# A change to a kernel

A Trainium2 kernel in raw Bass. Each change is traced through the code before it is run; then its result is given, and at the end why.

## The inputs

From the reference program:

~~~python
kernel_name = 'mk_lm_tower_d1_tok_ids512_r4_37d9fa'
~~~

The reference program's inputs, by name, type and shape:

~~~text
x: int32 [8, 1024]
L0_tok_emb_2: float32 [25000, 128]
L0_tok_emb_3: float32 [25000, 128]
L0_tok_emb_4: float32 [25000, 128]
L0_tok_proj_w: float32 [128, 384]
L0_tok_proj_b: float32 [128]
L0_attn_dw: float32 [128, 128, 3]
L0_attn_db: float32 [128]
L0_attn_wq_cr: float32 [128, 128]
L0_attn_bq_cr: float32 [128]
L0_attn_wk_cr: float32 [128, 128]
L0_attn_bk_cr: float32 [128]
L0_attn_wv_cr: float32 [128, 128]
L0_attn_bv_cr: float32 [128]
L0_attn_ln_cr_g: float32 [128]
L0_attn_ln_cr_b: float32 [128]
L0_attn_wq_d: float32 [128, 128]
L0_attn_bq_d: float32 [128]
L0_attn_wk_d: float32 [128, 128]
L0_attn_bk_d: float32 [128]
L0_attn_wv_d: float32 [128, 128]
L0_attn_bv_d: float32 [128]
L0_attn_ln_d_g: float32 [128]
L0_attn_ln_d_b: float32 [128]
L0_attn_wq_c: float32 [128, 128]
L0_attn_bq_c: float32 [128]
L0_attn_wk_c: float32 [128, 128]
L0_attn_bk_c: float32 [128]
L0_attn_wv_c: float32 [128, 128]
L0_attn_bv_c: float32 [128]
L0_attn_ln_c_g: float32 [128]
L0_attn_ln_c_b: float32 [128]
L0_attn_temp: float32 []
L0_attn_gw: float32 [3, 384]
L0_attn_gb: float32 [3]
L0_ffn_W_router: float32 [128, 32]
L0_ffn_b_router: float32 [32]
L0_ffn_W_up: float32 [8, 128, 341]
L0_ffn_b_up: float32 [8, 341]
L0_ffn_W_down: float32 [32, 341, 128]
L0_ffn_b_down: float32 [32, 128]
~~~

## The kernel

This version passes the check below. Parts that the changes do not touch are left out, as marked.

~~~python
from contextlib import ExitStack
import concourse.bass as bass
from concourse import mybir
ALU = mybir.AluOpType
ACT = mybir.ActivationFunctionType
AX_X = mybir.AxisListType.X
F32 = mybir.dt.float32
# ... lines 8 to 13 stand in the diff
TOK = B * S
TT = TOK // P
VOCAB = 25000
SD = S // 2
NE, GROUP = 32, 4
NG = NE // GROUP
DFF = 341
FC = 3
FP = (DFF + 1) // FC
TOPK = TOK // NE
HALVES = TOPK // P
LN_EPS = 1e-5
NORM_EPS = 1e-8
SCALE = 1.0 / float(C) ** 0.5
VW = 132
XW = C + NE
BR = 3
UNITS = NT * BR
CHUNKS = P // NE
SEQ_OF_CHUNK = B // CHUNKS
SPLIT = 1152
EARLY = 5
STEP = 7
BITS = 30
WCOL, _at = {}, 0
for _name, _width in (("conv", 3 * C), ("q_cr", C), ("k_cr", C), ("q_d", C), ("k_d", C), ("qk_c", 2 * C),
                      ("v_cr", VW), ("v_d", VW), ("v_c", VW)):
    WCOL[_name] = (_at, _at + _width)
    _at += _width
WSPLIT = _at
for _name, _width in (("v_nat", 3 * C), ("proj", 3 * C), ("router", NE)):
    WCOL[_name] = (_at, _at + _width)
    _at += _width
WALL = _at
COL = dict(db=0, bq_cr=1, bk_cr=2, bq_d=3, bk_d=4, ln_g=5, ln_b=8, bv=11, gw=14)
NCOL = 23
ROW, _at = {}, 0
for _name, _width in (("proj_b", C), ("bqk_c", 2 * C), ("bv", 3 * C), ("ln_g", 3 * C), ("ln_b", 3 * C),
# ... lines 52 to 54 left out
NROW = _at
CON, _at = {}, 0
for _name, _width in (("ident", P), ("same", P), ("upto", P), ("after", P), ("below", P), ("slot", TOPK),
# ... lines 58 to 79 left out
def named(word, b):
    bare = word.rstrip("+-")
    return bare[:-1], b + word.count("+") - word.count("-"), int(bare[-1])
# ... lines 83 to 88 left out
for _b in range(B + 1):
    for _i, _line in enumerate(FIRST if _b == 0 else SECOND if _b == 1 else STEADY):
        for _where, _part in enumerate(_line.split("|")):
# ... lines 92 to 94 left out
AT = {item: k for k, item in enumerate(ITEMS)}
# ... lines 96 to 123 left out
def build_program(nc, x_tok, emb, weights, cols, rows, consts, cand_bits, w_up, b_up, w_down, out):
    table = nc.dram_tensor("token_table", (TOK, XW), F32, kind="Internal").ap()
    with ExitStack() as ctx:
        def sb(name, shape, dt=F32):
            return ctx.enter_context(nc.sbuf_tensor(name, shape, dt))
        def sem(name):
            return ctx.enter_context(nc.semaphore(name))
        attn = ExitStack()
        def asb(name, shape, dt=F32):
            return attn.enter_context(nc.sbuf_tensor(name, shape, dt))
        scores = ctx.enter_context(nc.psum_tensor("scores", [P, 4 * 512], F32))
        turned = ctx.enter_context(nc.psum_tensor("turned", [P, 2 * 512], F32))
        mixed = ctx.enter_context(nc.psum_tensor("mixed", [P, 2 * 512], F32))
# ... lines 137 to 152 left out
        ids = asb("ids", [P, B, NT, 3], I32)
# ... lines 154 to 187 left out
        quot_i = scratch[:, 2 * HW:3 * HW].bitcast(I32).rearrange("p (g c) -> p g c", g=3)
        xw = scratch[:, 3 * HW:3 * HW + P + 3]
        xwi = scratch[:, 3 * HW + P + 3:3 * HW + 2 * (P + 3)].bitcast(I32)
# ... lines 191 to 284 left out
        def shared_bank(j):
            return (turned[:, 512:1024], mixed[:, 512:1024], turned[:, 0:512], mixed[:, 0:512])[j]
# ... lines 287 to 292 left out
        def prob_rows(b, half):
            at = (b % SEQ_OF_CHUNK) * NT + half * 4
            return prob[:].rearrange("p (u c) e -> p c u e", c=CHUNKS)[:, b // SEQ_OF_CHUNK, at:at + 4, :]
        @block.sync
        def _(sp):
            xf = x_tok.rearrange("b (t p) -> (b t) p", p=P)
            sp.wait_ge(setup_g, 1)
            sp.dma_start(xwi[:, 2:P + 2], xf).then_inc(tok_loaded, 16)
            sp.dma_start(xwi[1:TT, 0:2], xf[0:TT - 1, P - 2:P]).then_inc(tok_loaded, 16)
            sp.dma_start(xwi[0:TT - 1, P + 2:P + 3], xf[1:TT, 0:1], allow_slow_non_contiguous=True).then_inc(tok_loaded, 16)
            sp.dma_start(con[:], consts[:, 0:NEAR]).then_inc(loaded, 16)
            sp.dma_start(row[:], rows).then_inc(loaded, 16)
            sp.dma_start(col[:], cols).then_inc(loaded, 16)
            sp.dma_start(w[:], weights).then_inc(loaded, 16)
            for b in range(B):
                for half in range(2):
                    t = b * NT + half * 4
                    sp.wait_ge(h1_ok, t + 4)
                    sp.dma_start(tokens_out[:, t:t + 4, :], h1[:, half * 4:half * 4 + 4, :]).then_inc(h1_stored[half], 16)
                    sp.wait_ge(prob_ok, b * 2 + half + 1)
                    sp.dma_start(table_out[:, t:t + 4, :], trow[:, half * 4:half * 4 + 4, :]).then_inc(row_stored[half], 16)
            for half in range(2):
                sp.wait_ge(h1_stored[half], 16 * B)
                sp.wait_ge(row_stored[half], 16 * B)
        @block.tensor
        def _(pe):
# ... lines 319 to 322 left out
            def setup():
                pe.wait_ge(loaded, 64)
                pe.wait_ge(ids_ready, 1)
                for g in range(3):
                    last = pe.transpose(turned[:, g * TT:(g + 1) * TT],
# ... lines 328 to 376 left out
            def qk_raw_item(s, i, dst):
                pe.wait_ge(item_v, v_done("xT", s, i // 2))
                for j in range(2):
                    at = dst[:, j * 2 * C:(j + 1) * 2 * C]
                    last = product(at, xT_tile(2 * i + j), split("qk_c"))
# ... lines 382 to 406 left out
            def cos_item(which, s, half, dst):
                pe.wait_ge(qk_ready, s * 2 + half + 1)
                for j in range(4):
                    last = pe.transpose(dst[:, j * P:(j + 1) * P], qk_raw[:, half * 4 + j, which * C:(which + 1) * C], ident)
# ... lines 411 to 448 left out
            def score(n):
# ... lines 450 to 459 left out
                for half in range(1 if br == 0 else 2):
                    at = (n % 2) * S + half * 512
                    last = product(scores[:, at:at + 512], lhs, (k_hi[b % 2][br][:, half * 512:(half + 1) * 512],
# ... lines 463 to 512 left out
        def _(dve):
            def setup():
# ... lines 515 to 519 left out
                for i in range(BR):
                    step(dve.tensor_scalar(gate_w[:, 3 * i:3 * i + 3], col[:, COL["gw"] + 3 * i:COL["gw"] + 3 * i + 3],
                                           col[:, COL["ln_g"] + i:COL["ln_g"] + i + 1], None, ALU.mult))
# ... lines 523 to 533 left out
                for name in ("q_cr", "q_d"):
                    dve.tensor_scalar(W(name), W(name), SCALE, None, ALU.mult)
                    last = dve.tensor_scalar(col[:, COL["b" + name]:COL["b" + name] + 1],
                                             col[:, COL["b" + name]:COL["b" + name] + 1], SCALE, None, ALU.mult)
# ... lines 538 to 542 left out
                for i, name in enumerate(("v_cr", "v_d", "v_c")):
# ... lines 544 to 548 left out
                step(dve.tensor_scalar(v_mean[:], v_mean[:], 1.0 / C, None, ALU.mult))
                dve.wait_ge(setup_v, 11)
                for i, name in enumerate(("v_cr", "v_d", "v_c")):
# ... lines 552 to 555 left out
                for i, name in enumerate(("v_cr", "v_d", "v_c")):
# ... lines 557 to 566 left out
            def hashes():
# ... lines 568 to 574 left out
                def modulo(v, quot, quot_i):
                    step(dve.tensor_scalar(quot, v, 1.0 / VOCAB, None, ALU.mult))
                    step(dve.tensor_copy(quot_i, quot))
                    step(dve.tensor_copy(quot, quot_i))
                    step(dve.scalar_tensor_tensor(out=v, in0=quot, scalar=-float(VOCAB), in1=v,
                                                  op0=ALU.mult, op1=ALU.add))
                    step(dve.tensor_scalar(quot, v, 0.0, float(VOCAB), ALU.is_lt, ALU.mult))
                    step(dve.tensor_tensor(v, v, quot, ALU.add))
                    step(dve.tensor_scalar(quot, v, float(VOCAB), -float(VOCAB), ALU.is_ge, ALU.mult))
                    step(dve.tensor_tensor(v, v, quot, ALU.add))
                def longer(g, n):
                    step(dve.scalar_tensor_tensor(out=hashed[:, g, 0:n], in0=(hashed[:, g - 1, 0:n] if g else xw[:, 0:n]),
                                                  scalar=64.0, in1=xw[:, g + 1:g + 1 + n], op0=ALU.mult, op1=ALU.add))
# ... lines 588 to 594 left out
                for g in range(3):
                    last = dve.tensor_copy(ids[:].rearrange("p b t g -> p (b t) g")[:, :, g],
                                           turned[:, g * TT:(g + 1) * TT])
# ... lines 598 to 610 left out
            def token(k, s, t):
# ... lines 612 to 616 left out
                at = h[:, (s % 2) * NT + t, :]
                dve.tensor_tensor(at, item_bank(k)[:, 3 * P:4 * P], R("proj_b"), ALU.add).then_inc(item_v, 1)
                dve.wait_ge(item_v, V_COUNT[k + 1])
                dve.nop(nofuse=True)
                dve.bn_stats(st1[:, t, :], at).then_inc(ln1_stats, 1)
# ... lines 622 to 624 left out
            def cos_scale(s):
# ... lines 626 to 628 left out
                dve.tensor_scalar(inv_norm[:, 0:2 * NT:2], inv_norm[:, 0:2 * NT:2], inv_temp[:, 0:1], None,
                                  ALU.mult).then_inc(norm_v, 1)
                dve.wait_ge(norm_v, s * 2 + 2)
                for half in range(2):
                    part_qk = qk_raw[:, half * 4:half * 4 + 4, :].rearrange("p t (w c) -> p (t w) c", c=C)
                    dve.tensor_tensor(part_qk, part_qk, inv_norm[:, half * 8:half * 8 + 8].unsqueeze(2).to_broadcast([P, 8, C]),
                                      ALU.mult).then_inc(qk_ready, 1)
# ... lines 636 to 646 left out
            def route_probs(s, half):
# ... lines 648 to 653 left out
                dve.tensor_tensor(trow[:, half * 4:half * 4 + 4, C:XW], r_exp, r_inv[:].unsqueeze(2).to_broadcast([P, 4, NE]),
                                  ALU.mult).then_inc(prob_ok, 1)
                last = dve.tensor_tensor(prob_rows(s, half), r_exp, r_inv[:].unsqueeze(2).to_broadcast([P, 4, NE]), ALU.mult)
                last.then_inc(route_v, 1)
            def evict(k):
                name, s, j = ITEMS[k]
                at = slice(j * 512, j * 512 + 512)
# ... lines 661 to 666 left out
                elif name in ("q_cr", "q_d"):
                    br = ("q_cr", "q_d").index(name)
                    low_bias(k, q_lo[br][:, at], col[:, COL["b" + name]:COL["b" + name] + 1], q_hi[br][:, at])
                elif name in ("k_cr", "k_d"):
                    br = ("k_cr", "k_d").index(name)
                    low_bias(k, k_lo[s % 2][br][:, at], col[:, COL["b" + name]:COL["b" + name] + 1], k_hi[s % 2][br][:, at])
                elif name == "q_c":
                    low(k, q_lo[2][:, at], q_hi[2][:, at])
                elif name == "k_c":
                    low(k, k_lo[s % 2][2][:, at], k_hi[s % 2][2][:, at])
# ... lines 677 to 706 left out
            def tile_gate_logits(n):
                m = n % 2
                dve.wait_ge(rstd_ok, n + 1)
                dve.tensor_tensor(logit9[:, m, :, 0:BR], o[:, n % 4, :, C:C + 3].rearrange("p i g -> p g i"),
                                  rstd[:, m, :].unsqueeze(1).to_broadcast([P, 3, BR]), ALU.mult).then_inc(logit_c, 1)
# ... lines 712 to 715 left out
            def tile_gate(n):
# ... lines 717 to 720 left out
                dve.scalar_tensor_tensor(out=gate_r[:, m, :], in0=gate_e[:, m, :], scalar=gate_inv[:, m:m + 1],
                                         in1=rstd[:, m, :], op0=ALU.mult, op1=ALU.mult).then_inc(gate_r_ok, 1)
                dve.tensor_scalar(gate[:, m, :], gate_e[:, m, :], gate_inv[:, m:m + 1], None, ALU.mult).then_inc(scale_ok, 1)
# ... lines 724 to 726 left out
                for br in range(BR):
                    last = dve.scalar_tensor_tensor(out=u[:, m, br, :], in0=o[:, n % 4, br, 0:C],
                                                    scalar=gate_r[:, m, br:br + 1], in1=R("ln_g")[:, br * C:(br + 1) * C],
                                                    op0=ALU.mult, op1=ALU.mult)
# ... lines 731 to 768 left out
        def _(act):
            def high(k, dst, bias=0.0):
                act.wait_ge(item_full, k + 1)
                act.activation(dst, item_bank(k), ACT.Identity, bias=bias).then_inc(item_a, 1)
            def gram_copy(k, t):
                act.wait_ge(item_full, k + 1)
                src, dst = item_bank(k)[:, 0:3 * P].rearrange("p (g t) -> p g t", t=P), gramT_of(t)
                for g0, g1, at in (((0, 2, slice(1, P)), (2, 3, slice(2, P))) if t == 0 else
                                   ((0, 1, slice(0, P)), (1, 3, slice(0, P - 1))) if t == NT - 1 else
                                   ((0, 3, slice(0, P)),)):
                    last = act.activation(dst[:, g0:g1, at], src[:, g0:g1, at], ACT.Identity)
                last.then_inc(item_a, 1)
            def norm_squares(s, i):
                act.wait_ge(item_v, v_done("qk_raw", s, i))
                for t in (2 * i, 2 * i + 1):
                    for which in range(2):
                        last = act.activation(square[:, t, which * C:(which + 1) * C], qk_raw[:, t, which * C:(which + 1) * C],
                                              ACT.Square, accum_out=norm[:, 2 * t + which:2 * t + which + 1])
                    last.then_inc(sq_ready, 1)
            def evict(k):
                name, s, j = ITEMS[k]
                at = slice(j * 512, j * 512 + 512)
# ... lines 791 to 796 left out
                elif name in ("q_cr", "q_d"):
                    high(k, q_hi[("q_cr", "q_d").index(name)][:, at], col[:, COL["b" + name]:COL["b" + name] + 1])
                elif name in ("k_cr", "k_d"):
                    high(k, k_hi[s % 2][("k_cr", "k_d").index(name)][:, at], col[:, COL["b" + name]:COL["b" + name] + 1])
                elif name == "q_c":
                    high(k, q_hi[2][:, at])
                elif name == "k_c":
                    high(k, k_hi[s % 2][2][:, at])
# ... lines 805 to 824 left out
            def keep_turned(n, half):
# ... lines 826 to 829 left out
                act.activation(pT[:, n % 2, half * 512:half * 512 + 512], shared_bank(TURNED_ON[n, half]), ACT.Identity).then_inc(pT_ok, 1)
            def normalise(s, half):
                act.wait_ge(ln1_rstd, s * 2 + half + 1)
                for t in range(half * 4, half * 4 + 4):
                    act.activation(xn[:, t, :], h[:, (s % 2) * NT + t, :], ACT.Identity, bias=shift1[:, t:t + 1],
                                   scale=rstd1[:, t:t + 1]).then_inc(x_ready, 1)
            def tile_x2(n):
# ... lines 837 to 840 left out
                act.activation(trow[:, t, 0:C], h1[:, t, :], ACT.Identity, bias=shift2[:, m:m + 1],
                               scale=rstd2[:, m:m + 1]).then_inc(x2_ok, 1)
# ... lines 843 to 878 left out
        def _(pool):
            def gathers(s, t):
# ... lines 881 to 884 left out
                for g in range(3):
                    pool.indirect_dma_start(gram[:, t % 4, g, :], None, emb[g],
                                            bass.IndirectOffsetOnAxis(ap=ids[:, s, t, g:g + 1], axis=0)
                                            ).then_inc(gathered[t % 4], 16)
            def token_rstd(s, half):
# ... lines 890 to 893 left out
                pool.tensor_scalar(move, mv1[:, half * 4:half * 4 + 4, 0], -1.0, None, ALU.mult)
# ... lines 895 to 898 left out
                pool.tensor_tensor(move, move, part, ALU.mult).then_inc(ln1_rstd, 1)
# ... lines 900 to 905 left out
            def tile_rstd(n):
# ... lines 907 to 909 left out
                pool.tensor_tensor(sum_sq[:, m, :], s, s, ALU.mult).then_inc(rstd_g, 1)
                pool.wait_ge(rstd_g, n * 3 + 1)
                pool.nop(nofuse=True)
                pool.tensor_scalar(var_eps[:, m, :], sum_sq[:, m, :], LN_EPS, None, ALU.mult).then_inc(rstd_g, 1)
# ... lines 914 to 918 left out
            def tile_sum(n):
                m, t, b = n % 2, n % NT, n // NT
                pool.wait_ge(scale_ok, n + 1)
                pool.tensor_tensor(zb[:, m, :, :], R("ln_b").rearrange("p (i c) -> p i c", c=C),
                                   gate[:, m, :].unsqueeze(2).to_broadcast([P, BR, C]), ALU.mult).then_inc(z_g, 1)
# ... lines 924 to 934 left out
            def tile_rstd2(n):
# ... lines 936 to 939 left out
                pool.tensor_scalar(shift2[:, m:m + 1], mv2[:, m, 0:1], -1.0, None, ALU.mult)
# ... lines 941 to 944 left out
                pool.tensor_tensor(shift2[:, m:m + 1], shift2[:, m:m + 1], rstd2[:, m:m + 1], ALU.mult).then_inc(rstd2_ok, 1)
# ... lines 946 to 961 left out
                    token_rstd(0, 0)
            token_rstd(0, 1)
            cos_norm(0)
            for s in (2, 3):
                for k in items_at(s):
                    if ITEMS[k][0] == "gram":
                        gathers(*ITEMS[k][1:])
            for s in range(N + TAIL):
                if s % BR == 2 and 0 <= s - 8 < N:
                    tile_sum((s - 8) // BR)
                if s % BR == 2 and 0 <= s - 5 < N:
                    tile_rstd((s - 5) // BR)
                if s % BR == 1 and 0 <= s - 10 < N:
                    tile_rstd2((s - 10) // BR)
                for k in items_at(s + 2):
                    name, seq, j = ITEMS[k]
                    if name == "xT":
                        token_rstd(seq, j)
                    if name == "k_c" and j == 0:
                        cos_norm(seq)
                for k in items_at(s + 4):
                    name, seq, j = ITEMS[k]
                    if name == "gram" and j < NT:
                        gathers(seq, j)
        first_part.__exit__(None, None, None)
        attn.close()
        experts(nc, ctx, consts, con, prob, ones_row, scores, turned, mixed, table, cand_bits, w_up, b_up, w_down, out)
def experts(nc, ctx, consts, con, prob, ones_row, scores, turned, mixed, table, cand_bits, w_up, b_up, w_down, out):
    CT = TT // CHUNKS
    RW = P + 2
    def sb(name, shape, dt=F32):
        return ctx.enter_context(nc.sbuf_tensor(name, shape, dt))
    def sem(name):
        return ctx.enter_context(nc.semaphore(name))
    far = sb("far", [P, NCON - NEAR])
    far_in = sem("far_in")
    def K(name):
# ... lines 999 to 1016 stand in the diff
    upto_bf = sb("upto_bf", [P, P], BF16)
    after_bf = sb("after_bf", [P, P], BF16)
    below_bf = sb("below_bf", [P, P], BF16)
    slot_bf = sb("slot_bf", [P, TOPK], BF16)
    over = sb("over", [P, TT, NE], BF16)
    tie = sb("tie", [P, TT, NE], BF16)
    tie_in = sb("tie_in", [P, TT, NE], BF16)
    n_over = sb("n_over", [P, NE])
    room = sb("room", [P, NE])
    tie_tile = sb("tie_tile", [P, NE, TT + 1])
    keep = sb("keep", [P, NE, TT + 1])
    tie_before = sb("tie_before", [P, NE, TT + 1])
    tie_rank = sb("tie_rank", [P, TT, NE])
    chosen = sb("chosen", [P, TT + 1, NE], BF16)
    ranks = sb("ranks", [TT, NE, RW], BF16)
    before = sb("before", [TT, NE])
    reached = sb("reached", [TT, NE, TOPK], BF16)
    less = sb("less", [P, NE * HALVES, P], BF16)
    n_less = sb("n_less", [P, NE * HALVES])
    tile_no = sb("tile_no", [P, NE * HALVES])
    slot_f = sb("slot_f", [P, NE * HALVES])
    slots = sb("slots", [P, NE * HALVES], I32)
    EB, XB = GROUP, 8
    AHEAD = 3
    warm = sb("warm", [FP, 1])
    bup = sb("bup", [FP, NG * FC])
    wu = sb("wu", [P, 2, DFF])
    wd = sb("wd", [FP, EB, FC, C])
    xg = sb("xg", [P, XB, HALVES, XW])
    xT = sb("xT", [P, 2, TOPK])
# ... lines 1047 to 1053 stand in the diff
    made_g = sem("made_g")
    odd_ok = sem("odd_ok")
# ... lines 1056 to 1063 stand in the diff
    masks = sem("masks")
    sums_t = sem("sums_t")
    pick_v = sem("pick_v")
    chosen_ok = sem("chosen_ok")
    rank_t = sem("rank_t")
    rank_a = sem("rank_a")
    before_t = sem("before_t")
    before_v = sem("before_v")
    reached_ok = sem("reached_ok")
    row_t = sem("row_t")
    row_v = sem("row_v")
    row_a = sem("row_a")
    slots_v = sem("slots_v")
    slots_ok = sem("slots_ok")
    bup_in = sem("bup_in")
    wu_in = [sem(f"wu_in{j}") for j in range(2)]
    wd_in = [sem(f"wd_in{j}") for j in range(EB)]
    x_in = [sem(f"x_in{j}") for j in range(XB)]
    xt_t = sem("xt_t")
    xt_v = sem("xt_v")
    up_t = sem("up_t")
    hid_a = sem("hid_a")
    down_t = sem("down_t")
    y_v = sem("y_v")
    added = sem("added")
    ones_set = sem("ones_set")
    rows_out = out.rearrange("b s c -> (b s) c")
    def lap(e, buffers):
        return (e // buffers + 1) * 16
    def slot_bank(k):
        k = k % 8
        return (scores[:, k * 512:(k + 1) * 512] if k < 4 else turned[:, (k - 4) * 512:(k - 3) * 512] if k < 6
                else mixed[:, (k - 6) * 512:(k - 5) * 512])
    CUTS = (0, 3, 9, 18, NE)
    def chunk(e):
        return next(n for n, end in enumerate(CUTS[1:]) if e < end)
    row_banks = [(half, e0, min(3, NE - e0)) for e0 in range(0, NE, 3) for half in range(HALVES)]
    block = ctx.enter_context(nc.Block())
# ... lines 1102 to 1108 stand in the diff
            if g >= 2:
                sp.wait_ge(up_t, (g - 1) * GROUP)
            sp.dma_start(wu[:, g % 2, :], w_up[g, :, :]).then_inc(wu_in[g % 2], 16)
        def load_down(e):
            if e >= EB:
                sp.wait_ge(down_t, e - EB + 1)
            sp.dma_start(wd[:, e % EB, :, :], w_down[e, :, :].rearrange("(c p) h -> p c h", p=FP)).then_inc(wd_in[e % EB], 16)
        for e in range(NE):
            if e % GROUP == 0:
                load_up(e // GROUP)
            load_down(e)
    @block.tensor
    def _(pe):
        for u in range(CT):
# ... lines 1123 to 1141 stand in the diff
        pe.wait_ge(made_g, 1)
        pe.wait_ge(masks, 1)
        for q in range(4):
            last = pe.matmul(turned[:, 0:512], ones_bf[:], over[:, q * 16:(q + 1) * 16, :], start=(q == 0), stop=(q == 3))
        last.then_inc(sums_t, 1)
        pe.wait_ge(masks, 2)
        pe.wait_ge(prob_copied, 4)
        for q in range(4):
            last = pe.matmul(scores[:, q * 512:(q + 1) * 512], ones_bf[:], tie[:, q * 16:(q + 1) * 16, :],
                             start=True, stop=True)
        last.then_inc(sums_t, 1)
        pe.wait_ge(pick_v, 1)
        for q in range(4):
            last = pe.matmul(slot_bank(4 + q), upto_bf[:], tie[:, q * 16:(q + 1) * 16, :], start=True, stop=True)
        last.then_inc(sums_t, 1)
        pe.wait_ge(chosen_ok, 1)
        for e in range(NE):
            dst = slot_bank(e // 4)[0:TT, (e % 4) * P:(e % 4 + 1) * P]
            pe.matmul(dst, chosen[:, 1:TT + 1, e], upto_bf[:], start=True, stop=False)
            last = pe.matmul(dst, chosen[:, 0:TT, e], after_bf[:], start=False, stop=True)
            if e % 4 == 3:
                last.then_inc(rank_t, 1)
        pe.wait_ge(rank_a, 8)
        pe.matmul(scores[0:TT, 0:NE], below_bf[0:TT, 0:TT], ranks[:, :, P - 1], start=True, stop=True).then_inc(before_t, 1)
        pe.wait_ge(before_v, 1)
        for n, (half, e0, m) in enumerate(row_banks):
            pe.wait_ge(reached_ok, min(e0 + m, NE))
            if n >= 8:
                pe.wait_ge((row_v, row_a)[half], (n - 8) // 2 + 1)
            for i in range(m):
                last = pe.matmul(slot_bank(n)[:, i * RW:(i + 1) * RW], reached[:, e0 + i, half * P:(half + 1) * P],
                                 ranks[:, e0 + i, :], start=True, stop=True)
            last.then_inc(row_t, 1)
        pe.wait_ge(row_v, len(row_banks) // 2)
        pe.wait_ge(row_a, len(row_banks) // 2)
        def turn(e):
            pe.wait_ge(x_in[e % XB], HALVES * lap(e, XB))
# ... lines 1179 to 1182 left out
                                    xg[:, e % XB, half, 0:C], ident)
            last.then_inc(xt_t, 1)
        def up_bank(e):
            return scores[:, 1024:2048] if e % 2 == 0 else turned[:]
        def up(e):
            g = e // GROUP
            if e % GROUP == 0:
                pe.wait_ge(wu_in[g % 2], lap(g, 2))
            pe.wait_ge(xt_v, e + 1)
            if e >= 2:
                pe.wait_ge(hid_a, e - 1)
            for c in range(FC):
                n = FP if c < FC - 1 else FP - 1
                last = pe.matmul(up_bank(e)[0:n, c * TOPK:(c + 1) * TOPK], wu[:, g % 2, c * FP:c * FP + n],
                                 xT[:, e % 2, :], start=True, stop=True)
            last.then_inc(up_t, 1)
        def down(e):
            pe.wait_ge(wd_in[e % EB], lap(e, EB))
            pe.wait_ge(hid_a, e + 1)
            if e >= 2:
                pe.wait_ge(y_v, e - 1)
            for half in range(HALVES):
                for c in range(FC):
                    last = pe.matmul(mixed[:, (e % 2) * 512 + half * C:(e % 2) * 512 + (half + 1) * C],
                                     hid[:, e % 2, c, half * P:(half + 1) * P], wd[:, e % EB, c, :],
                                     start=(c == 0), stop=(c == FC - 1))
            last.then_inc(down_t, 1)
        pe.wait_ge(ones_set, 2)
        turn(0)
        up(0)
        turn(1)
        for e in range(NE):
            if e + 1 < NE:
                up(e + 1)
            down(e)
            if e + 2 < NE:
                turn(e + 2)
    @block.vector
    def _(dve):
        dve.memset(cand[:], 1 << (BITS - 1)).then_inc(cand_ok, 1)
        dve.wait_ge(bits_in, 32)
        dve.wait_ge(far_in, 16)
# ... lines 1225 to 1249 stand in the diff
        dve.wait_ge(thr_t, 1)
        dve.tensor_copy(thr[:], turned[:, 512:512 + NE]).then_inc(thr_v, 1)
        dve.wait_ge(thr_v, 2)
        everywhere = thr[:].unsqueeze(1).to_broadcast([P, CT, NE])
        for mask, op in ((over, ALU.is_gt), (tie, ALU.is_equal)):
            for c in range(CHUNKS):
                last = dve.tensor_tensor(mask[:, c * CT:(c + 1) * CT, :], prob[:, c:TT:CHUNKS, :], everywhere, op)
            last.then_inc(masks, 1)
        dve.wait_ge(sums_t, 1)
        dve.tensor_reduce(n_over[:], turned[:, 0:512].rearrange("p (t e) -> p e t", e=NE), AX_X, ALU.add).then_inc(pick_v, 1)
        dve.wait_ge(sums_t, 2)
        for q in range(4):
            last = dve.tensor_copy(tie_tile[:, :, 1 + q * 16:17 + q * 16],
                                   scores[:, q * 512:(q + 1) * 512].rearrange("p (t e) -> p e t", e=NE))
        last.then_inc(pick_v, 1)
        dve.wait_ge(pick_v, 2)
        dve.tensor_scalar(room[:], n_over[:], -1.0, float(TOPK), ALU.mult, ALU.add)
        dve.tensor_tensor_scan(tie_before[:].rearrange("p e t -> p (e t)"), keep[:].rearrange("p e t -> p (e t)"),
                               tie_tile[:].rearrange("p e t -> p (e t)"), 0.0, ALU.mult, ALU.add).then_inc(pick_v, 1)
        dve.wait_ge(pick_v, 3)
        dve.wait_ge(sums_t, 3)
        for n, part in enumerate((turned, mixed)):
            last = dve.tensor_tensor(tie_rank[:, n * 32:(n + 1) * 32, :], part[:].rearrange("p (t e) -> p t e", e=NE),
                                     tie_before[:].rearrange("p e t -> p t e")[:, n * 32:(n + 1) * 32, :], ALU.add)
        last.then_inc(pick_v, 1)
        dve.wait_ge(pick_v, 4)
        dve.tensor_tensor(tie_in[:], tie_rank[:], room[:].unsqueeze(1).to_broadcast([P, TT, NE]),
                          ALU.is_le).then_inc(pick_v, 1)
        dve.wait_ge(pick_v, 5)
        dve.tensor_tensor(tie_in[:], tie_in[:], tie[:], ALU.mult).then_inc(pick_v, 1)
        dve.wait_ge(pick_v, 6)
        dve.tensor_tensor(chosen[:, 1:TT + 1, :], tie_in[:], over[:], ALU.add).then_inc(chosen_ok, 1)
        dve.wait_ge(before_t, 1)
        dve.tensor_copy(before[:], scores[0:TT, 0:NE]).then_inc(before_v, 1)
        dve.wait_ge(before_v, 1)
        def reach(e0, e1):
            for e in range(e0, min(e1, NE)):
                dve.tensor_scalar(reached[:, e, :], slot_bf[0:TT, :], before[:, e:e + 1], None,
                                  ALU.is_gt).then_inc(reached_ok, 1)
        def finish_slots(n):
# ... lines 1290 to 1293 left out
            dve.tensor_scalar(second, second, 0.5, P / 2.0, ALU.mult, ALU.add)
            at = slice(e0 * HALVES, e1 * HALVES)
            dve.tensor_scalar(slot_f[:, at], tile_no[:, at], float(P), -float(P), ALU.mult, ALU.add).then_inc(slots_v, 1)
            dve.wait_ge(slots_v, n + 1)
            dve.tensor_tensor(slots[:, at], slot_f[:, at], n_less[:, at], ALU.add).then_inc(slots_ok, 1)
        reach(0, 9)
        for n, (half, e0, m) in enumerate(row_banks):
            if half == 0:
                dve.wait_ge(row_t, n + 1)
                for i in range(m):
                    k = (e0 + i) * HALVES + half
                    dve.tensor_scalar(less[:, k, :], slot_bank(n)[:, i * RW:i * RW + P],
                                      K("slotcol")[:, half:half + 1], None, ALU.is_lt, ALU.add, accum_out=n_less[:, k:k + 1])
                at = slice(e0 * HALVES + half, (e0 + m - 1) * HALVES + half + 1, HALVES)
                dve.tensor_copy(tile_no[:, at], slot_bank(n)[:, 0:m * RW].rearrange("p (i r) -> p i r", r=RW)[:, :, P]
                                ).then_inc(row_v, 1)
                reach(e0 + 9, e0 + 12)
                if e0 in CUTS[1:]:
                    finish_slots(CUTS.index(e0) - 1)
        finish_slots(len(CUTS) - 2)
        def copy_x(e):
            dve.wait_ge(xt_t, e + 1)
            if e >= 2:
                dve.wait_ge(up_t, e - 1)
            dve.tensor_copy(xT[:, e % 2, :], scores[:, (e % 2) * 512:(e % 2) * 512 + TOPK]).then_inc(xt_v, 1)
        def weigh(e):
            dve.wait_ge(down_t, e + 1)
            if e >= EB:
                dve.wait_ge(added, (e - (EB - 1)) * 32)
            for half in range(HALVES):
                last = dve.tensor_scalar(yw[:, e % EB, half, :],
                                         mixed[:, (e % 2) * 512 + half * C:(e % 2) * 512 + (half + 1) * C],
                                         xg[:, e % XB, half, C + e:C + e + 1], None, ALU.mult)
            last.then_inc(y_v, 1)
        copy_x(0)
        copy_x(1)
        for e in range(NE):
            weigh(e)
            if e + 2 < NE:
# ... lines 1333 to 1339 stand in the diff
                           ACT.Identity).then_inc(prob_copied, 1)
        act.wait_ge(odd_ok, 1)
        with act.Fori(0, BITS - 1) as k:
            act.wait_ge(cand_ok, k + 1)
            act.activation(below_a[:], odd[:], ACT.Sign, bias=cand[:].bitcast(F32), scale=-1.0,
                           accum_out=count_a[:]).then_inc(counted_a, 1)
        act.wait_ge(far_in, 16)
        act.activation(upto_bf[:], K("upto"), ACT.Identity).then_inc(made, 1)
        act.activation(after_bf[:], K("after"), ACT.Identity).then_inc(made, 1)
        act.activation(below_bf[:], K("below"), ACT.Identity).then_inc(made, 1)
        act.activation(slot_bf[:], K("slot"), ACT.Identity).then_inc(made, 1)
        act.wait_ge(made_g, 1)
        for q in range(8):
            act.wait_ge(rank_t, q + 1)
            act.activation(ranks[:, 4 * q:4 * q + 4, 0:P], slot_bank(q)[0:TT, :].rearrange("p (e t) -> p e t", t=P),
                           ACT.Identity).then_inc(rank_a, 1)
        for n, (half, e0, m) in enumerate(row_banks):
            if half == 1:
                act.wait_ge(row_t, n + 1)
                for i in range(m):
                    k = (e0 + i) * HALVES + half
                    act.activation(less[:, k, :], slot_bank(n)[:, i * RW:i * RW + P], ACT.Sign,
                                   bias=K("slotmid")[:, half:half + 1], scale=-1.0, accum_out=n_less[:, k:k + 1])
                at = slice(e0 * HALVES + half, (e0 + m - 1) * HALVES + half + 1, HALVES)
                act.activation(tile_no[:, at], slot_bank(n)[:, 0:m * RW].rearrange("p (i r) -> p i r", r=RW)[:, :, P],
                               ACT.Identity).then_inc(row_a, 1)
        def silu(e):
            act.wait_ge(up_t, e + 1)
            if e >= 2:
                act.wait_ge(down_t, e - 1)
            src = scores[:, 1024:2048] if e % 2 == 0 else turned[:]
            for c in range(FC):
                n = FP if c < FC - 1 else FP - 1
                k = e // GROUP * FC + c
                last = act.activation(hid[0:n, e % 2, c, :], src[0:n, c * TOPK:(c + 1) * TOPK], ACT.Silu,
                                      bias=bup[0:n, k:k + 1])
            last.then_inc(hid_a, 1)
        act.wait_ge(bup_in, 16)
        act.activation(warm[:], bup[:, 0:1], ACT.Silu)
        act.wait_ge(ones_set, 2)
        for e in range(NE):
# ... lines 1381 to 1386 stand in the diff
        pool.memset(keep[:, :, 1:TT + 1], 1.0)
        pool.memset(keep[:, :, 0:1], 0.0)
        pool.memset(chosen[:, 0:1, :], 0.0)
        pool.memset(ranks[:, :, P:P + 1], 1.0)
        pool.memset(ranks[:, :, P + 1:RW], 0.0).then_inc(made_g, 1)
        pool.wait_ge(made_g, 1)
        for j in range(2):
            pool.memset(hid[96:FP, j, FC - 1, :], 1.0).then_inc(ones_set, 1)
        def gather(e):
            if e == 0 or chunk(e) != chunk(e - 1):
                pool.wait_ge(slots_ok, chunk(e) + 1)
            if e >= XB:
                pool.wait_ge(y_v, e - XB + 1)
            for half in range(HALVES):
                k = e * HALVES + half
                pool.indirect_dma_start(xg[:, e % XB, half, :], None, table,
                                        bass.IndirectOffsetOnAxis(ap=slots[:, k:k + 1], axis=0)).then_inc(x_in[e % XB], 16)
        def scatter(e):
            if e >= 1:
                pool.wait_ge(added, e * 32)
            pool.wait_ge(y_v, e + 1)
            for half in range(HALVES):
                k = e * HALVES + half
                pool.indirect_dma_start(rows_out, bass.IndirectOffsetOnAxis(ap=slots[:, k:k + 1], axis=0),
                                        yw[:, e % EB, half, :], None, compute_op=ALU.add).then_inc(added, 16)
        for e in range(AHEAD):
            gather(e)
        for e in range(NE):
            if e + AHEAD < NE:
                gather(e + AHEAD)
            scatter(e)
        pool.wait_ge(added, NE * 32)
def kernel(**inputs):
    import numpy as np
    import concourse.bacc as bacc
    from concourse.bass_utils import run_bass_kernel_spmd
    g = {k: np.ascontiguousarray(v) for k, v in inputs.items()}
    def a(name):
        return g["L0_attn_" + name]
    zero3 = np.zeros((C, VW - C), np.float32)
    parts = [a("dw").transpose(1, 2, 0).reshape(C, 3 * C), a("wq_cr").T, a("wk_cr").T, a("wq_d").T, a("wk_d").T,
             a("wq_c").T, a("wk_c").T]
    for br in ("cr", "d", "c"):
        parts += [a(f"wv_{br}").T, zero3]
    parts += [a(f"wv_{br}") for br in ("cr", "d", "c")]
    parts += [g["L0_tok_proj_w"].reshape(C, 3, C).transpose(2, 1, 0).reshape(C, 3 * C)]
    parts += [g["L0_ffn_W_router"]]
    weights = np.ascontiguousarray(np.concatenate(parts, axis=1))
    gw = a("gw").reshape(3, 3, C).transpose(2, 1, 0).reshape(C, 9)
    cols = np.ascontiguousarray(np.concatenate(
        [np.stack([a("db"), a("bq_cr"), a("bk_cr"), a("bq_d"), a("bk_d")] + [a(f"ln_{n}_g") for n in ("cr", "d", "c")]
                  + [a(f"ln_{n}_b") for n in ("cr", "d", "c")] + [a(f"bv_{n}") for n in ("cr", "d", "c")], axis=1), gw],
        axis=1))
    rows1 = np.concatenate([g["L0_tok_proj_b"], a("bq_c"), a("bk_c")] + [a(f"bv_{n}") for n in ("cr", "d", "c")]
                           + [a(f"ln_{n}_g") for n in ("cr", "d", "c")] + [a(f"ln_{n}_b") for n in ("cr", "d", "c")]
                           + [g["L0_ffn_b_router"], a("gb"), a("temp").reshape(1)])
    rows = np.ascontiguousarray(np.broadcast_to(rows1[None, :], (P, NROW)))
    i = np.arange(P)
    consts = np.ascontiguousarray(np.concatenate([
        np.eye(P), (i[:, None] % NE) == (i[None, :] % NE), i[:, None] <= i[None, :], i[:, None] > i[None, :],
        i[:, None] < i[None, :], np.broadcast_to(np.arange(1, TOPK + 1), (P, TOPK)),
# ... lines 1448 to 1464 stand in the diff
~~~

## The check

Each version is built for the chip and then run in the instruction-level simulator with its race detector on. The run must end, and the outputs must be finite and agree with the reference within bounds. A version can fail by a data race, a semaphore race, a deadlock, NaN or inf, wrong values, a read of memory that it has not written, or a refusal by the build. The simulator fills memory that was never written with NaN and refuses most reads of bytes that still belong to an earlier tile.

## Change 1, to the kernel above

~~~diff
--- before.py
+++ after.py
@@ -8,6 +8,7 @@
 F32R = mybir.dt.float32r
 BF16 = mybir.dt.bfloat16
 I32 = mybir.dt.int32
+F16 = mybir.dt.float16
 B, S, C = 8, 1024, 128
 P = 128
 NT = S // P
@@ -999,18 +1000,21 @@
         lo, hi = CON[name]
         return con[:, lo:hi] if hi <= NEAR else far[:, lo - NEAR:hi - NEAR]
     ident = K("ident")
-    same_twice = sb("same_twice", [P, P])
+    less_one = sb("less_one", [P, P], F16)
+    less_two = sb("less_two", [P, P], F16)
+    fours = sb("fours", [NE + 1, P], F16)
+    limits = sb("limits", [NE + 1, 2], F16)
     bits_i = sb("bits_i", [P, BITS + 1], I32)
-    bits_f = sb("bits_f", [P, BITS + 1])
+    bits_x = sb("bits_x", [P, BITS + 1], I32)
     probT = sb("probT", [P, CT * P])
     odd = sb("odd", [P, CT * P - SPLIT])
     below = sb("below", [P, CT * P], BF16)
     below_a = sb("below_a", [P, CT * P - SPLIT], BF16)
-    count = sb("count", [P, 1])
-    count_a = sb("count_a", [P, 1])
+    count = sb("count", [P, 1], F16)
+    count_a = sb("count_a", [P, 1], F16)
     cand = sb("cand", [P, 1], I32)
-    cand_next = sb("cand_next", [P, 1], I32)
-    drop = sb("drop", [P, 1], I32)
+    if_kept = sb("if_kept", [P, 1], I32)
+    if_dropped = sb("if_dropped", [P, 1], I32)
     thr_row = sb("thr_row", [NE, P])
     thr = sb("thr", [P, NE])
     ones_bf = sb("ones_bf", [P, P], BF16)
@@ -1047,7 +1051,8 @@
     hid = sb("hid", [FP, 2, FC, TOPK])
     yw = sb("yw", [P, EB, HALVES, C])
     bits_in = sem("bits_in")
-    twice_ok = sem("twice_ok")
+    less_ok = sem("less_ok")
+    limits_set = sem("limits_set")
     prob_turned = sem("prob_turned")
     prob_copied = sem("prob_copied")
     made = sem("made")
@@ -1056,8 +1061,7 @@
     counted = sem("counted")
     counted_a = sem("counted_a")
     totalled = sem("totalled")
-    cand_c = sem("cand_c")
-    drop_ok = sem("drop_ok")
+    both_ok = sem("both_ok")
     cand_ok = sem("cand_ok")
     thr_v = sem("thr_v")
     thr_t = sem("thr_t")
@@ -1102,7 +1106,7 @@
     @block.sync
     def _(sp):
         sp.dma_start(bits_i[:], cand_bits[0]).then_inc(bits_in, 16)
-        sp.dma_start(bits_f[:], cand_bits[1]).then_inc(bits_in, 16)
+        sp.dma_start(bits_x[:], cand_bits[1]).then_inc(bits_in, 16)
         sp.dma_start(far[:], consts[:, NEAR:NCON]).then_inc(far_in, 16)
         sp.dma_start(bup[:], b_up.rearrange("p g c -> p (g c)")).then_inc(bup_in, 16)
         def load_up(g):
@@ -1123,19 +1127,24 @@
             last = pe.transpose(scores[:, u * P:(u + 1) * P], prob[:, u * CHUNKS:(u + 1) * CHUNKS, :].rearrange("p c e -> p (c e)"), ident)
             if u % 4 == 3:
                 last.then_inc(prob_turned, 1)
-        pe.wait_ge(twice_ok, 1)
+        pe.wait_ge(less_ok, 2)
+        pe.wait_ge(limits_set, 2)
         def total(k):
+            pe.wait_ge(cand_ok, k + 1)
+            pe.matmul(turned[:, 0:1], fours[:], limits[:, 0:1], start=True, stop=False)
             pe.wait_ge(counted_a, k + 1)
-            pe.matmul(turned[:, 0:1], K("same"), count_a[:], start=True, stop=False)
+            pe.matmul(turned[:, 0:1], less_one[:], count_a[:], start=False, stop=False)
             pe.wait_ge(counted, k + 1)
-            pe.matmul(turned[:, 0:1], same_twice[:], count[:], start=False, stop=True).then_inc(totalled, 1)
+            pe.matmul(turned[:, 0:1], less_two[:], count[:], start=False, stop=True).then_inc(totalled, 1)
         with pe.Fori(0, (BITS - 1) // STEP) as g:
             for j in range(STEP):
                 total(g * STEP + j)
         for k in range((BITS - 1) // STEP * STEP, BITS - 1):
             total(k)
+        pe.wait_ge(cand_ok, BITS)
+        pe.matmul(turned[:, 0:1], fours[:], limits[:, 1:2], start=True, stop=False)
         pe.wait_ge(counted, BITS)
-        pe.matmul(turned[:, 0:1], K("same"), count[:], start=True, stop=True).then_inc(totalled, 1)
+        pe.matmul(turned[:, 0:1], less_one[:], count[:], start=False, stop=True).then_inc(totalled, 1)
         pe.wait_ge(thr_v, 1)
         pe.transpose(turned[:, 512:512 + NE], thr_row[:], ident[0:NE, 0:NE]).then_inc(thr_t, 1)
         pe.wait_ge(made, 4)
@@ -1225,25 +1234,22 @@
         dve.wait_ge(prob_copied, 4)
         dve.tensor_scalar(odd[:].bitcast(I32), probT[:, SPLIT:].bitcast(I32), 1, None, ALU.bitwise_or
                           ).then_inc(odd_ok, 1)
-        def try_bit(k, tokens, limit):
+        def try_bit(k, tokens):
             dve.wait_ge(cand_ok, k + 1)
             dve.tensor_scalar(below[:, 0:tokens], probT[:, 0:tokens], cand[:].bitcast(F32), None, ALU.is_lt, ALU.add,
                               accum_out=count[:]).then_inc(counted, 1)
-            dve.tensor_tensor(cand_next[:], cand[:], bits_i[:, bass.ds(k + 1, 1)], ALU.bitwise_or).then_inc(cand_c, 1)
+            dve.tensor_tensor(if_kept[:], cand[:], bits_i[:, bass.ds(k + 1, 1)], ALU.bitwise_or).then_inc(both_ok, 1)
+            dve.tensor_tensor(if_dropped[:], cand[:], bits_x[:, bass.ds(k, 1)], ALU.bitwise_xor).then_inc(both_ok, 1)
+            dve.wait_ge(both_ok, k * 2 + 2)
             dve.wait_ge(totalled, k + 1)
-            dve.scalar_tensor_tensor(out=drop[:], in0=turned[:, 0:1], scalar=float(limit), in1=bits_f[:, bass.ds(k, 1)],
-                                     op0=ALU.is_gt, op1=ALU.mult).then_inc(drop_ok, 1)
-            dve.wait_ge(drop_ok, k + 1)
-            dve.wait_ge(cand_c, k + 1)
-            dve.tensor_tensor(cand[:], cand_next[:], drop[:], ALU.bitwise_xor).then_inc(cand_ok, 1)
-        def try_half(k):
-            try_bit(k, SPLIT, 2 * (TOK - TOPK) - CHUNKS * (CT * P - SPLIT))
+            dve.scalar_tensor_tensor(out=cand[:].bitcast(F32), in0=turned[:, 0:1], scalar=if_dropped[:].bitcast(F32),
+                                     in1=if_kept[:].bitcast(F32), op0=ALU.max, op1=ALU.min).then_inc(cand_ok, 1)
         with dve.Fori(0, (BITS - 1) // STEP) as g:
             for j in range(STEP):
-                try_half(g * STEP + j)
+                try_bit(g * STEP + j, SPLIT)
         for k in range((BITS - 1) // STEP * STEP, BITS - 1):
-            try_half(k)
-        try_bit(BITS - 1, CT * P, TOK - TOPK)
+            try_bit(k, SPLIT)
+        try_bit(BITS - 1, CT * P)
         dve.wait_ge(cand_ok, BITS + 1)
         dve.wait_ge(made_g, 1)
         dve.tensor_scalar(thr_row[:], thr_row[:], cand[0:NE, :].bitcast(F32), None, ALU.add).then_inc(thr_v, 1)
@@ -1333,7 +1339,8 @@
                 copy_x(e + 2)
     @block.scalar
     def _(act):
-        act.activation(same_twice[:], K("same"), ACT.Identity, scale=2.0).then_inc(twice_ok, 1)
+        act.activation(less_one[:], K("same"), ACT.Identity, scale=-4.0).then_inc(less_ok, 1)
+        act.activation(less_two[:], K("same"), ACT.Identity, scale=-8.0).then_inc(less_ok, 1)
         for q in range(4):
             act.wait_ge(prob_turned, q + 1)
             act.activation(probT[:, q * 512:(q + 1) * 512], scores[:, q * 512:(q + 1) * 512],
@@ -1381,6 +1388,11 @@
             silu(e)
     @block.gpsimd
     def _(pool):
+        pool.memset(fours[:], 4.0).then_inc(limits_set, 1)
+        for j, limit in enumerate((2 * (TOK - TOPK) - CHUNKS * (CT * P - SPLIT), TOK - TOPK)):
+            pool.memset(limits[0:NE, j:j + 1], limit / NE)
+            last = pool.memset(limits[NE:NE + 1, j:j + 1], 0.5)
+        last.then_inc(limits_set, 1)
         pool.memset(ones_bf[:], 1.0)
         pool.memset(thr_row[:], 0.0)
         pool.memset(tie_tile[:, :, 0:1], 0.0)
@@ -1448,17 +1460,18 @@
         i[:, None] + 1 + P * np.arange(HALVES)[None, :], i[:, None] + 0.5 + P * np.arange(HALVES)[None, :]], axis=1).astype(np.float32))
     bits = np.concatenate([1 << np.arange(BITS - 1, -1, -1), [0]])
     bits_i = np.ascontiguousarray(np.broadcast_to(bits.astype(np.int32), (P, BITS + 1)))
-    bits_f = np.ascontiguousarray(np.broadcast_to(bits.astype(np.float32), (P, BITS + 1)))
+    swaps = bits | np.concatenate([bits[1:], [0]])
+    bits_x = np.ascontiguousarray(np.broadcast_to(swaps.astype(np.int32), (P, BITS + 1)))
     w_down = np.ascontiguousarray(np.concatenate([g["L0_ffn_W_down"], g["L0_ffn_b_down"][:, None, :]], axis=1))
     b_up = np.ascontiguousarray(np.concatenate([g["L0_ffn_b_up"], np.zeros((NG, 1), np.float32)], axis=1)
                                 .reshape(NG, FC, FP).transpose(2, 0, 1))
     arrays = dict(x_tok=g["x"], emb_2=g["L0_tok_emb_2"], emb_3=g["L0_tok_emb_3"], emb_4=g["L0_tok_emb_4"],
-                  weights=weights, cols=cols, rows=rows, consts=consts, bits_i=bits_i, bits_f=bits_f, w_up=g["L0_ffn_W_up"], b_up=b_up, w_down=w_down)
+                  weights=weights, cols=cols, rows=rows, consts=consts, bits_i=bits_i, bits_x=bits_x, w_up=g["L0_ffn_W_up"], b_up=b_up, w_down=w_down)
     nc = bacc.Bacc("TRN2", target_bir_lowering=False, num_devices=1)
     ap = {n: nc.dram_tensor(f"in_{n}", v.shape, mybir.dt.from_np(v.dtype), kind="ExternalInput").ap()
           for n, v in arrays.items()}
     out = nc.dram_tensor("out_h", (B, S, C), F32, kind="ExternalOutput").ap()
     build_program(nc, ap["x_tok"], (ap["emb_2"], ap["emb_3"], ap["emb_4"]), ap["weights"], ap["cols"], ap["rows"],
-                  ap["consts"], (ap["bits_i"], ap["bits_f"]), ap["w_up"], ap["b_up"], ap["w_down"], out)
+                  ap["consts"], (ap["bits_i"], ap["bits_x"]), ap["w_up"], ap["b_up"], ap["w_down"], out)
     r = run_bass_kernel_spmd(nc, [{f"in_{n}": v for n, v in arrays.items()}], core_ids=[0])
     return r.results[0]["out_h"]
~~~

### Trace

1. Hunks in order.
- Header: adds `F16`.
- Buffers: `same_twice` gives way to `less_one`, `less_two` [128,128], `fours` [33,128] and `limits` [33,2], all F16. `bits_f` becomes `bits_x` I32, `count` and `count_a` become F16, and `cand_next`/`drop` become `if_kept`/`if_dropped` I32.
- Semaphores: `twice_ok`, `cand_c` and `drop_ok` go; `less_ok`, `limits_set` and `both_ok` come.
- Sync: the second bits DMA targets `bits_x`.
- Tensor: `total` gains a `cand_ok` wait and a `fours` x `limits` matmul into `turned[:, 0:1]`, and the stationary operands are negative. The last round is changed alike.
- Vector: `try_bit` loses `limit`, builds both successors and selects with max/min.
- Scalar: two scaled copies of `same`. Gpsimd: memsets of `fours` and `limits`. Host: `swaps`.

2. Constants. TOK = 8192, TT = 64, CHUNKS = 4, CT = 16, CT*P = 2048, TOPK = 256, BITS = 30, STEP = 7. Limit 0 is 2*7936 - 4*896 = 12288, and 12288/32 = 384. Limit 1 is 7936, and 7936/32 = 248. F16 holds 384, 248, 0.5, 4, -4 and -8 exactly.

3. Does the sum decide as before? `fours` x `limits` gives 4*(32*384 + 0.5) = 49154. Then -4 times the `count_a` totals and -8 times the `count` totals are added. The result is 4*(limit + 0.5 - T), with T = count_a + 2*count summed over the four rows of one expert. T <= limit gives at least 2.0 and T > limit gives at most -2.0. All terms are integers well below 2^24, so FP32 accumulation is exact. The last round uses `less_one` with `count` alone and limit 7936, which matches the old `K("same")` form.

4. Are F16 counts exact? `count` reaches at most 1152 in the halves and 2048 in the last trial. `count_a` lies in -896..896. F16 holds every integer up to 2048, so even an accumulation carried out in F16 would be exact. The `odd` tensor has bit 0 set while `cand` in rounds 0..28 has bit 0 clear, so Sign never meets equality.

5. Does max/min select the right bit pattern? Candidates stay below 1<<30, so as floats they are below 2.0, at most 0x3FFFFFFF. Kept: max(psum >= 2, if_dropped) is at least 2, and min with `if_kept` < 2 returns `if_kept`. Dropped: max(<= -2, if_dropped >= 0) is `if_dropped`, and min with the larger `if_kept` leaves it. The factor 4 is exactly what makes 0.5 clear the 2.0 bound. Positive floats order as their bit patterns, and no NaN pattern lies in this range. Subnormals would need bits 29 down to 23 all dropped, which would mean an expert's 256th largest softmax probability is tiny. With 32 experts and 8192 tokens that is implausible.

6. Host indices. bits = 2^29..2^0, 0, which is 31 entries. At k = 0 `cand` is 2^29, `if_kept` = 2^29|2^28, and `if_dropped` = 2^29 ^ (2^29|2^28) = 2^28. At k = 14, with prefix p and bit 15 set, the results are p|2^15|2^14 and p|2^14. At k = 29, bits_i[30] = 0 and bits_x[29] = 1|0, which gives `cand` or `cand` with bit 0 cleared. `swaps` has 31 entries, which fits the buffer.

7. Vector queue hazards. The Trainium skill's VectorE page says a same-engine read-after-write needs a semaphore. Round k writes `if_kept` and `if_dropped`, each with `both_ok` +1. `dve.wait_ge(both_ok, k * 2 + 2)` asks for 2 at k=0, 30 at k=14 and 60 at k=29, and each total is reached only by both writes. Overwriting them next round waits on `cand_ok >= k+2`, which only the selecting instruction posts after its reads.

8. Can `cand` be overwritten while read? Its readers are the count instruction, the ACT bias and the two bitwise ops. The bitwise ops are closed by `both_ok`, and count by `totalled` through `counted`. ACT closes through `counted_a`, which PE awaits before the matmul that leads to `totalled`. In the last round ACT has no read left, since its Fori ends at 28.

9. The matmul into `turned` is now issued before the counts arrive. Could it collide with DVE reading the previous total in that bank? `pe.wait_ge(cand_ok, k + 1)` needs the memset plus k selections, so selection k-1 has completed its PSUM read. k=0 needs 1, k=28 needs 29, and the last round's `BITS` = 30 is memset plus 29. Selection k waits on `totalled`, posted by the group's last matmul. PE writes complete in order, so the first two matmuls need no increment. No other engine touches `turned` bank 0 in this phase: ACT's `probT` copies read `scores`, and the threshold transpose writes bank 1 after `thr_v`.

10. Accumulation bits. The first matmul has start=True and M=128, so all four quadrants of the column are overwritten. The later two use start=False and add. No second group is open in that bank. K=33 followed by K=128 is only a difference in contraction, and both operands of each matmul are F16 starting at partition 0. The moving slice `limits[:, 1:2]` starts on an element boundary.

11. Count buffers. `count` of round k+1 is written after `cand_ok >= k+2`, hence after the matmul that read it. `count_a` is held by ACT's wait on the same value.

12. Who writes the new constants? `less_one` and `less_two` each post `less_ok`, and PE waits for 2. `fours` posts 1, and the last of four `limits` memsets posts the second increment. Do the three unsignalled memsets finish first? The GPSIMD page says an instruction completes when all eight cores are done and each core takes its shares in turn, so completion of the last covers the earlier ones. They write disjoint bytes. The start partitions are 0 and 32, and `limits[NE:NE+1]` fills row 32, so all 33 rows are written. `bits_x` is covered by `bits_in` 32.

13. Operand legality. The selection reads one tensor from PSUM, one from SBUF and an FP32 pointer scalar, and writes FP32 to SBUF; one PSUM tensor is allowed. An accumulator output in F16 is the open point: a builder check on low-precision accumulation could refuse `accum_out=count[:]` or `count_a[:]`. The Trainium skill states no such ban for either engine, and the printed lines do not settle it. Rejecting int32 is the only stated type limit for accumulator reads.

14. Space: 512 bytes of `same_twice` become about 772 per partition, a small growth. The semaphore count is unchanged. No name of a removed buffer or semaphore remains in the printed lines.

15. Weighing. Values, ordering and PSUM use all close. The riskiest new access is the early start=True matmul on `turned[:, 0:1]`, closed by `pe.wait_ge(cand_ok, k + 1)`. The residual risk is a refusal by the build of the F16 accumulator output. The forecast is a pass.

Verdict before the run: it passes the check (chance of passing: 84 in 100).

### Result

The version was refused by the build.

~~~text
ValueError: Not accumulating in float32! This might be a precision bug. Fix or silence `with nc.allow_low_precision(reason=...):`
  line 1474, in kernel: build_program(nc, ap["x_tok"], (ap["emb_2"], ap["emb_3"], ap["emb_4"]), ap["weights"], ap["cols"], ap["rows"],
  line 989, in build_program: experts(nc, ctx, consts, con, prob, ones_row, scores, turned, mixed, table, cand_bits, w_up, b_up, w_down, out)
  line 1340, in experts: @block.scalar
  line 1351, in _: act.activation(below_a[:], odd[:], ACT.Sign, bias=cand[:].bitcast(F32), scale=-1.0,
~~~

## Trying a fix

Step 13 named this fault as the open point. The message's `act.activation(below_a[:], odd[:], ACT.Sign, ...)` accumulates into `count_a`, now F16; `count` in `try_bit` is an F16 `accum_out` too. Both must be F32, and their partners `less_one`, `less_two`, `fours` and `limits` follow to keep one matmul dtype.

~~~diff
--- before.py
+++ after.py
@@ -9,5 +9,4 @@
 BF16 = mybir.dt.bfloat16
 I32 = mybir.dt.int32
-F16 = mybir.dt.float16
 B, S, C = 8, 1024, 128
 P = 128
@@ -1001,8 +1000,8 @@
         return con[:, lo:hi] if hi <= NEAR else far[:, lo - NEAR:hi - NEAR]
     ident = K("ident")
-    less_one = sb("less_one", [P, P], F16)
-    less_two = sb("less_two", [P, P], F16)
-    fours = sb("fours", [NE + 1, P], F16)
-    limits = sb("limits", [NE + 1, 2], F16)
+    less_one = sb("less_one", [P, P])
+    less_two = sb("less_two", [P, P])
+    fours = sb("fours", [NE + 1, P])
+    limits = sb("limits", [NE + 1, 2])
     bits_i = sb("bits_i", [P, BITS + 1], I32)
     bits_x = sb("bits_x", [P, BITS + 1], I32)
@@ -1011,6 +1010,6 @@
     below = sb("below", [P, CT * P], BF16)
     below_a = sb("below_a", [P, CT * P - SPLIT], BF16)
-    count = sb("count", [P, 1], F16)
-    count_a = sb("count_a", [P, 1], F16)
+    count = sb("count", [P, 1])
+    count_a = sb("count_a", [P, 1])
     cand = sb("cand", [P, 1], I32)
     if_kept = sb("if_kept", [P, 1], I32)
~~~

Both accumulator outputs become F32, as before the change, and every matmul of the group again has two F32 operands. The constants and sums stay exact, so the max/min selection still decides as traced. The four constants now take 1544 bytes per partition instead of 772, which the printed buffers likely leave room for. The main risk is a second refusal or a race in the new selection that the first error hid; neither shows in the printed lines. Chance of passing: 87 in 100.

The patched version failed with a data race.

~~~text
RaceCondition: Serialization hazard (Pool instruction with Q7 core 2 writing SBUF partitions 32-47 then Pool instruction with Q7 core 0 writing SBUF partitions 32-47): the earlier instruction is Pool instruction #1121 and engine Pool is only synchronized with Pool instructions through #1120 when the current instruction issues; two Q7 cores both reading, or both writing, the same 16 SBUF partitions at the same time can corrupt data and hang the Pool engine (seen on trn2 hardware). Make the Pool engine wait for the earlier instruction's completion before it issues the current one.
Earlier instruction:
I-18122 :  PL Memset out=[dt.float32@fours_set:[[128, 33], [1, 128]]] mode=Const constant=1082130432  update:S[limits_set]++1
Current instruction:
I-18124 :  PL Memset out=[dt.float32@limits_set+64:[[2, 1], [1, 1]]] mode=Const constant=1056964608 
~~~

### A second try, on top of the first

The refusal over F16 accumulation is gone, and a race that it hid now shows. Pool cores count from the operand's start partition. `fours[:]` starts at partition 0, so core 2 writes row 32. `limits[NE:NE + 1, j:j + 1]` starts at partition 32, so core 0 writes there; nothing makes Pool wait for core 2, although the bytes are disjoint. Step 12 checked bytes and completion, not which core works on which partitions. The same slip stands at the other end: `ones_bf[:]` puts core 2 back on partitions 32-47 behind core 0. A wait before the row write alone would leave that. The repair starts every memset at partition 0: fill all of `limits` with 0.5, wait because the bytes are overwritten, then write rows 0 to 31. PE must then wait for three increments.

~~~diff
--- before.py
+++ after.py
@@ -1128,5 +1128,5 @@
                 last.then_inc(prob_turned, 1)
         pe.wait_ge(less_ok, 2)
-        pe.wait_ge(limits_set, 2)
+        pe.wait_ge(limits_set, 3)
         def total(k):
             pe.wait_ge(cand_ok, k + 1)
@@ -1389,7 +1389,8 @@
     def _(pool):
         pool.memset(fours[:], 4.0).then_inc(limits_set, 1)
+        pool.memset(limits[:], 0.5).then_inc(limits_set, 1)
+        pool.wait_ge(limits_set, 2)
         for j, limit in enumerate((2 * (TOK - TOPK) - CHUNKS * (CT * P - SPLIT), TOK - TOPK)):
-            pool.memset(limits[0:NE, j:j + 1], limit / NE)
-            last = pool.memset(limits[NE:NE + 1, j:j + 1], 0.5)
+            last = pool.memset(limits[0:NE, j:j + 1], limit / NE)
         last.then_inc(limits_set, 1)
         pool.memset(ones_bf[:], 1.0)
~~~

All setup memsets up to `made_g` now start at partition 0, so each group of 16 partitions stays with one core, and the later `hid` memsets stand behind `pool.wait_ge(made_g, 1)`. The wait for 2 orders the overwrite of rows 0 to 31; row 32 keeps 0.5. The third increment follows that wait, and PE's wait for 3 covers the last write. What remains is a hazard further on, in the new selection or its waits, that this one hid. Chance of passing: 88 in 100.

The patched version passed the check.

The run confirms the two patches together, not on a chip; no run tested a hunk of the second alone. They cure both faults, keep the max/min selection and give up float16 counts and operands. "Both must be F32" says more than the message does: it names the scalar call only, and it offers `with nc.allow_low_precision(reason=...)` as another way. No run tried `count` alone in F16. The first try looked for a hidden race only in the new selection; the race stood in the printed `fours` and `limits` memsets.

## Why change 1 failed

The rule comes from the message: the builder wants the accumulator output of a scalar `activation` in float32, unless `with nc.allow_low_precision(reason=...)` silences the check. Before the change, `sb`'s default dtype `F32` kept both `accum_out` buffers in float32. Whether the vector form is checked at all is not settled.

The runs showed a second fault. Two Q7 cores must not both write, or both read, the same 16 partitions at the same time, even at disjoint bytes, and a core that has finished its share goes on to the next Pool instruction without waiting for the others. Before the change, the printed Pool setup memsets up to `made_g` all started at partition 0, and the `hid` memsets stood behind `pool.wait_ge(made_g, 1)`.

On a chip. The build refuses this version, so no program exists and nothing reaches a chip.

The trace in hindsight. Step 13 reached the deciding place and let it go. It wrote that a check on low-precision accumulation "could refuse `accum_out=count[:]` or `count_a[:]`", then leaned on the pages about the hardware, and step 15 kept this as a residual risk under a forecast of a pass. Those pages closed nothing about the builder. The printed code showed that both declarations gain `F16` and that both are `accum_out` targets.

Step 4 is right on exactness, which answers whether values would be wrong, not whether the build accepts the operand.

Step 12 had the second fault in hand. It noted that "The start partitions are 0 and 32" and that the bytes are disjoint, but did not ask which core serves partition 32 in each memset. Its argument about the completion of the last memset holds and answers another question. So step 15's "Values, ordering and PSUM use all close" is false for ordering: the Pool memsets were still open. The first result tested no ordering claim, because the build stopped there. The patched version passed with steps 7 to 11 left as they stood, apart from the dtype.

To carry over. When a change narrows a buffer's dtype, find every `accum_out` that targets it: exact arithmetic does not satisfy the builder's check. For Pool instructions with no wait between them, compare start partitions and work out which core serves each group of 16; disjoint bytes are not enough.
